# Expert slot records: scatter by accumulate-add onto a zeroed table, with 1-based token numbers and a computed spare row for empty slots

A Trainium2 kernel in raw Bass, reviewed for correctness before it was run.

## The reference

~~~python
import numpy as np
import jax
import jax.numpy as jnp
def _softmax(x, axis=-1):
    return jax.nn.softmax(x, axis=axis)
def _gelu(x):
    return jax.nn.gelu(x, approximate=True)
def _silu(x):
    return jax.nn.silu(x)
def _sigmoid(x):
    return jax.nn.sigmoid(x)
def _layernorm(x, axis=-1, eps=1e-05):
    m = jnp.mean(x, axis=axis, keepdims=True)
    v = jnp.var(x, axis=axis, keepdims=True)
    return (x - m) / jnp.sqrt(v + eps)
def _scatter_add(tgt, idx, src, axis=0):
    return tgt.at[idx].add(src)
def _segment_sum(src, seg, n):
    return jax.ops.segment_sum(src, seg, n)
kernel_name = 'mk_seq_postln_d1_jaxref_r8_aacaab'
def setup_inputs(seed: int=0):
    np.random.seed(seed)
    _w = jnp.asarray
    def _L0_attn_setup():
        import jax, jax.numpy as jnp
        import numpy as np
        NUM_HEADS = 16
        key = jax.random.key(seed)
        x = jax.random.normal(key, (4, 256, 128), dtype=jnp.float32)
        return {'x': x}
    _L0_attn_in = _L0_attn_setup()
    def _L0_ffn_setup():
        import jax, jax.numpy as jnp
        import numpy as np
        E, K, NG, TG = (64, 8, 8, 4)
        CAP = 128
        SCALE = 2.5
        def _route(x_flat, gate_weight, e_bias):
            T = x_flat.shape[0]
            logits = x_flat.astype(jnp.float32) @ gate_weight.astype(jnp.float32).T
            scores = jax.nn.sigmoid(logits)
            sfc = scores + e_bias[None, :]
            group_scores = jax.lax.top_k(sfc.reshape(T, NG, E // NG), 2)[0].sum(-1)
            _, gidx = jax.lax.top_k(group_scores, TG)
            gmask = jnp.zeros((T, NG), jnp.float32).at[jnp.arange(T)[:, None], gidx].set(1.0)
            smask = jnp.repeat(gmask, E // NG, axis=1)
            tmp = jnp.where(smask > 0, sfc, 0.0)
            _, topk_idx = jax.lax.top_k(tmp, K)
            topk_w = jnp.take_along_axis(scores, topk_idx, axis=1)
            topk_w = topk_w / (topk_w.sum(-1, keepdims=True) + 1e-20)
            return (topk_idx, topk_w * SCALE)
        def _moe_forward(hidden_states, gate_weight, e_bias, w1, w2, w3, shared_gate, shared_up, shared_down):
            B, S, H = hidden_states.shape
            T = B * S
            x = hidden_states.reshape(T, H)
            topk_idx, topk_w = _route(x, gate_weight, e_bias)
            Sk = T * K
            flat_e = topk_idx.reshape(-1)
            order = jnp.argsort(flat_e)
            sorted_e = flat_e[order]
            counts = jax.ops.segment_sum(jnp.ones((Sk,), jnp.int32), flat_e, num_segments=E)
            offsets = jnp.cumsum(counts) - counts
            pos = jnp.arange(Sk) - offsets[sorted_e]
            tok_sorted = x[order // K]
            xe = jnp.zeros((E, CAP, H), x.dtype).at[sorted_e, pos].set(tok_sorted, mode='drop')
            h = jax.nn.silu(jnp.einsum('ech,efh->ecf', xe, w1)) * jnp.einsum('ech,efh->ecf', xe, w3)
            ye = jnp.einsum('ecf,ehf->ech', h, w2)
            pos_c = jnp.minimum(pos, CAP - 1)
            vals = ye[sorted_e, pos_c]
            vals = jnp.where((pos < CAP)[:, None], vals, 0.0)
            flat_w = topk_w.reshape(-1)[order].astype(vals.dtype)
            flat_t = (jnp.arange(Sk) // K)[order]
            out = jax.ops.segment_sum(vals * flat_w[:, None], flat_t, num_segments=T)
            shared = jax.nn.silu(x @ shared_gate.T) * (x @ shared_up.T) @ shared_down.T
            return (out + shared).reshape(B, S, H)
        key = jax.random.key(seed)
        ks = jax.random.split(key, 9)
        B, S, H, F = (1, 256, 128, 64)
        bound = 1.0 / 32.0
        return {'hidden_states': jax.random.normal(ks[0], (B, S, H), jnp.float32), 'gate_weight': jax.random.uniform(ks[1], (E, H), jnp.float32, -bound, bound), 'e_bias': jnp.zeros((E,), jnp.float32), 'w1': jax.random.normal(ks[2], (E, F, H), jnp.float32) * 0.02, 'w2': jax.random.normal(ks[3], (E, H, F), jnp.float32) * 0.02, 'w3': jax.random.normal(ks[4], (E, F, H), jnp.float32) * 0.02, 'shared_gate': jax.random.normal(ks[5], (2 * F, H), jnp.float32) * 0.02, 'shared_up': jax.random.normal(ks[6], (2 * F, H), jnp.float32) * 0.02, 'shared_down': jax.random.normal(ks[7], (H, 2 * F), jnp.float32) * 0.02}
    _L0_ffn_in = _L0_ffn_setup()
    _d = {'L0_attn_x': _L0_attn_in['x'], 'L0_ffn_gate_weight': _L0_ffn_in['gate_weight'], 'L0_ffn_e_bias': _L0_ffn_in['e_bias'], 'L0_ffn_w1': _L0_ffn_in['w1'], 'L0_ffn_w2': _L0_ffn_in['w2'], 'L0_ffn_w3': _L0_ffn_in['w3'], 'L0_ffn_shared_gate': _L0_ffn_in['shared_gate'], 'L0_ffn_shared_up': _L0_ffn_in['shared_up'], 'L0_ffn_shared_down': _L0_ffn_in['shared_down']}
    _x0 = _d['L0_attn_x']
    _d['L0_attn_x'] = jax.random.normal(jax.random.fold_in(jax.random.key(seed), 1), (8, 512, 128), dtype=_x0.dtype)
    del _x0
    return _d
def reference(L0_attn_x, L0_ffn_gate_weight, L0_ffn_e_bias, L0_ffn_w1, L0_ffn_w2, L0_ffn_w3, L0_ffn_shared_gate, L0_ffn_shared_up, L0_ffn_shared_down):
    def _L0_attn_ref(x):
        import jax, jax.numpy as jnp
        import numpy as np
        NUM_HEADS = 16
        B, T, D = x.shape
        H = NUM_HEADS
        hd = D // H
        xh = x.reshape(B, T, H, hd)
        x_centered = xh - jnp.mean(xh, axis=1, keepdims=True)
        corr = jnp.einsum('bthd,bThd->bhtT', x_centered, x_centered)
        corr = jax.nn.softmax(corr, axis=-1)
        out = jnp.einsum('bhtT,bThd->bthd', corr, xh)
        return out.reshape(B, T, D)
    def _L0_ffn_ref(hidden_states, gate_weight, e_bias, w1, w2, w3, shared_gate, shared_up, shared_down):
        import jax, jax.numpy as jnp
        import numpy as np
        E, K, NG, TG = (64, 8, 8, 4)
        CAP = 128
        SCALE = 2.5
        def _route(x_flat, gate_weight, e_bias):
            T = x_flat.shape[0]
            logits = x_flat.astype(jnp.float32) @ gate_weight.astype(jnp.float32).T
            scores = jax.nn.sigmoid(logits)
            sfc = scores + e_bias[None, :]
            group_scores = jax.lax.top_k(sfc.reshape(T, NG, E // NG), 2)[0].sum(-1)
            _, gidx = jax.lax.top_k(group_scores, TG)
            gmask = jnp.zeros((T, NG), jnp.float32).at[jnp.arange(T)[:, None], gidx].set(1.0)
            smask = jnp.repeat(gmask, E // NG, axis=1)
            tmp = jnp.where(smask > 0, sfc, 0.0)
            _, topk_idx = jax.lax.top_k(tmp, K)
            topk_w = jnp.take_along_axis(scores, topk_idx, axis=1)
            topk_w = topk_w / (topk_w.sum(-1, keepdims=True) + 1e-20)
            return (topk_idx, topk_w * SCALE)
        def _moe_forward(hidden_states, gate_weight, e_bias, w1, w2, w3, shared_gate, shared_up, shared_down):
            B, S, H = hidden_states.shape
            T = B * S
            x = hidden_states.reshape(T, H)
            topk_idx, topk_w = _route(x, gate_weight, e_bias)
            Sk = T * K
            flat_e = topk_idx.reshape(-1)
            order = jnp.argsort(flat_e)
            sorted_e = flat_e[order]
            counts = jax.ops.segment_sum(jnp.ones((Sk,), jnp.int32), flat_e, num_segments=E)
            offsets = jnp.cumsum(counts) - counts
            pos = jnp.arange(Sk) - offsets[sorted_e]
            tok_sorted = x[order // K]
            xe = jnp.zeros((E, CAP, H), x.dtype).at[sorted_e, pos].set(tok_sorted, mode='drop')
            h = jax.nn.silu(jnp.einsum('ech,efh->ecf', xe, w1)) * jnp.einsum('ech,efh->ecf', xe, w3)
            ye = jnp.einsum('ecf,ehf->ech', h, w2)
            pos_c = jnp.minimum(pos, CAP - 1)
            vals = ye[sorted_e, pos_c]
            vals = jnp.where((pos < CAP)[:, None], vals, 0.0)
            flat_w = topk_w.reshape(-1)[order].astype(vals.dtype)
            flat_t = (jnp.arange(Sk) // K)[order]
            out = jax.ops.segment_sum(vals * flat_w[:, None], flat_t, num_segments=T)
            shared = jax.nn.silu(x @ shared_gate.T) * (x @ shared_up.T) @ shared_down.T
            return (out + shared).reshape(B, S, H)
        return _moe_forward(hidden_states, gate_weight, e_bias, w1, w2, w3, shared_gate, shared_up, shared_down)
    x = L0_attn_x
    x = _layernorm(x + _L0_attn_ref(x), axis=-1)
    x = _layernorm(x + _L0_ffn_ref(x, L0_ffn_gate_weight, L0_ffn_e_bias, L0_ffn_w1, L0_ffn_w2, L0_ffn_w3, L0_ffn_shared_gate, L0_ffn_shared_up, L0_ffn_shared_down), axis=-1)
    return x
_drawn_inputs = setup_inputs
def setup_inputs(seed=0):
    import zlib
    import numpy as np
    out = dict(_drawn_inputs(seed))
    spreads = {'L0_ffn_e_bias': (0.0, 0.8)}
    factors = {'L0_ffn_gate_weight': 8.0,
     'L0_ffn_w1': 8.0,
     'L0_ffn_w2': 8.0,
     'L0_ffn_w3': 8.0,
     'L0_ffn_shared_gate': 8.0,
     'L0_ffn_shared_up': 8.0,
     'L0_ffn_shared_down': 8.0}
    for name, (base, spread) in spreads.items():
        noise = np.random.default_rng([zlib.crc32(name.encode()), seed]).standard_normal(out[name].shape)
        drawn = base * np.exp(spread * noise) if base else spread * noise
        out[name] = jnp.asarray(drawn.astype(out[name].dtype))
    for name, factor in factors.items():
        out[name] = (out[name] * factor).astype(out[name].dtype)
    return out
~~~

## The kernel before

This version passed the check below.

Parts that the change does not touch are left out, as marked.

~~~python
from contextlib import ExitStack
import concourse.bass as bass
from concourse import mybir
ALU = mybir.AluOpType
ACT = mybir.ActivationFunctionType
AX = mybir.AxisListType
F32 = mybir.dt.float32
BF16 = mybir.dt.bfloat16
I32 = mybir.dt.int32
U32 = mybir.dt.uint32
P = 128
BATCHES, TOKENS, DIM = 8, 512, 128
HEADS = 16
HD = DIM // HEADS
TILES = TOKENS // P
VCOLS = HD + 1
PARTS = 3
ROWS = 6 * HD
HEAD_ROWS = 64
SHIFT_LIMIT = 60.0
EXPERTS, TOP, GROUPS, TOP_GROUPS = 64, 8, 8, 4
PER_GROUP = EXPERTS // GROUPS
CAP = 128
SLOTS = EXPERTS * CAP
FF = 64
SCALE = 2.5
NORM_EPS = 1e-5
ALL_TOKENS = BATCHES * TOKENS
REC = DIM + EXPERTS + 1
W_COL, TOK_COL = DIM, DIM + EXPERTS
SUMS = 3
ACC_ROWS = ALL_TOKENS + CAP
GROUP_OF = 4
STEPS = EXPERTS // GROUP_OF
BELOW_ALL = -1e30
LARGEST_LOG = 1e19
QUAD = 4
QUADS = HEADS // QUAD
UNITS = 2 * QUADS
SLOTS_PER_BATCH = 2 * UNITS
CHUNKS = 2 * HEADS
BANK = {"mean": 1, "lr0": 0, "lr1": 1, "xt": 0, "gate": 1, "logits": 0, "up": 0, "lr2": 1, "down": 0, "lr3": 1,
        "pos": 0, "lr4": 1, "totals": 0, "lr5": 1, "lr6": 0, "lr7": 1}
SLOT_OF = {"mean": 0, "lr0": 3, "lr1": 4, "xt": 5, "logits": 6, "gate": 6, "up": 7, "lr2": 9, "down": 9, "lr3": 11,
           "pos": 12, "lr4": 13, "totals": 13, "lr5": 14, "lr6": 15, "lr7": 15}
NORM_SLOT, X1T_SLOT, EXP_SLOT, SIGMOID_SLOT = 3, 5, 6, 7
ACT_TAKES = {3: 11, 6: 15}
COPY_SLOT = {0: 7, 1: 10, 2: 14, 3: 2}
TURN_SLOT = {0: 8, 1: 10, 2: 14, 3: 2}
PREP_JOBS = ["mean"] + [f"lr{j}" for j in range(8)]
POST_JOBS = ["xt", "logits", "gate", "up", "down", "pos", "totals"]
WEIGHT_JOBS = EXPERTS // 4 + EXPERTS // 8
PHASES = {"prologue": ["mean"], "first": PREP_JOBS, "mid": list(SLOT_OF), "last": POST_JOBS, "epilogue": POST_JOBS}
RUNS = {"prologue": 1, "first": 1, "mid": BATCHES - 2, "last": 1, "epilogue": 1}
PREP_STEPS = ["high", "rest", "middle", "low", "r24", "r40", "l0", "l24", "l40",
              "square", "norms", "largest", "slow", "neg_small", "shift"]
POST_STEPS = (["y"] + [f"stats{i}" for i in range(4)] + [f"moments{i}" for i in range(4)]
# ... lines 58 to 63 left out
ACT_POST_STEPS = ["log", "rstd0", "exp_gate", "gate_log", "gate_sigmoid"]
SUM_STEPS = ["half", "y"] + [f"stats{i}" for i in range(4)] + [f"moments{i}" for i in range(4)]
SCALE_STEPS = ["minus_mean", "veps", "r2", "vr2", "corr", "rstd", "offset"]
def post_norm_block(nc, x, gate_w, e_bias, w1, w2, w3, s_gate, s_up, s_down, out):
    with ExitStack() as ctx:
        def sb(name, shape, dt=F32):
            return ctx.enter_context(nc.sbuf_tensor(name, shape, dt))
        def psum(name, shape, dt=F32):
            return ctx.enter_context(nc.psum_tensor(name, shape, dt))
        def sem(name):
            return ctx.enter_context(nc.semaphore(name))
        records = nc.dram_tensor("records", (SLOTS, REC), F32, kind="Internal").ap()
        sums = [nc.dram_tensor(f"sums{j}", (ACC_ROWS, DIM), F32, kind="Internal").ap() for j in range(SUMS)]
        ident = sb("ident", [P, P])
        ident_b = sb("ident_b", [P, P], BF16)
        mean_w = sb("mean_w", [P, P])
        before_b = sb("before_b", [P, P], BF16)
        ones_b = sb("ones_b", [P, P], BF16)
        lower = sb("lower", [P, GROUPS, GROUPS])
        slot_base_i = sb("slot_base_i", [P, EXPERTS], I32)
        slot_base = sb("slot_base", [P, EXPERTS])
        token_i = sb("token_i", [P, TILES], I32)
        token = sb("token", [P, TILES])
        eps = sb("eps", [P, 1])
        blank_i = sb("blank_i", [P, 1], I32)
        blank = sb("blank", [P, REC])
        bias = sb("bias", [P, EXPERTS])
        small_w = sb("small_w", [P, 4, P])
        small_T = sb("small_T", [P, 4, P])
        large = sb("large", [P, 2 * EXPERTS * P])
        w13 = large[:, 0:EXPERTS * P].rearrange("p (e c) -> p e c", c=P)
        w2n = sb("w2n", [P, EXPERTS, FF])
        X = sb("X", [P, BATCHES * TILES * DIM])
        V = sb("V", [P, TILES, HEADS, VCOLS])
        centred = sb("centred", [P, 3, TILES * DIM])
        xc, rest, square = (centred[:, k, :] for k in range(3))
        norms = sb("norms", [P, TILES * HEADS])
        largest = sb("largest", [P, 1])
        largest_all = sb("largest_all", [P, 1])
        slow_flag = sb("slow_flag", [P, BATCHES], I32)
        neg_small = sb("neg_small", [P, 1])
        shift = sb("shift", [P, BATCHES])
        shift_now = sb("shift_now", [P, 1])
        AK = sb("AK", [P, TILES, HEADS, HEAD_ROWS], BF16)
        AQ = sb("AQ", [P, TILES, HEADS, HEAD_ROWS], BF16)
        LR = sb("LR", [P, HEADS // 2, 2, TOKENS], BF16)
        E = large[:, EXPERTS * P:].rearrange("p (u i k t) -> p u i k t", u=2, i=QUAD, k=2)
        OT = sb("OT", [P, TOKENS])
        rden = sb("rden", [P, TILES, QUAD])
        O = sb("O", [P, TILES, DIM])
# ... lines 114 to 156 left out
        best = sb("best", [P, TILES, 8])
        recs = [sb(f"rec{k}", [P, TILES, REC]) for k in range(2)]
        indices = [sb(f"index{k}", [P, TILES * 8], U32) for k in range(2)]
        Z = sb("Z", [P, BATCHES * TILES * DIM])
        w2bd = large[:, EXPERTS * P:].rearrange("p (r c) -> p r c", c=2 * DIM)
        free_f32 = AK[:, :, :, :].rearrange("p a b c -> p (a b c)").bitcast(F32)
        slots_flat = X[:, 0:4 * GROUP_OF * REC]
        slots_in = X[:, 0:4 * GROUP_OF * REC].rearrange("p (s r) -> p s r", s=4)
        eh = X[:, 4 * GROUP_OF * REC:4 * GROUP_OF * REC + 2 * GROUP_OF * FF].rearrange(
            "p (s i f) -> p s i f", s=2, i=GROUP_OF)
        xeT = free_f32[:, 0:2 * GROUP_OF * CAP].rearrange("p (s c) -> p s c", s=2)
        h = free_f32[:, 8 * CAP:8 * CAP + 8 * FF].rearrange("p (s f) -> p s f", s=2)
        ehT = free_f32[:, 8 * CAP + 8 * FF:12 * CAP + 8 * FF].rearrange("p (s c) -> p s c", s=2)
        ye = centred[:, 0:2, :].rearrange("p s (i d) -> p s i d", i=GROUP_OF)
        weight = sb("weight", [P, 4, GROUP_OF])
        number = sb("number", [P, 4, GROUP_OF])
        target = sb("target", [P, 2, GROUP_OF], U32)
        last_stats = sb("last_stats", [P, 2, TILES, 6])
        last_moments = sb("last_moments", [P, 2, TILES, 2])
# ... lines 176 to 188 left out
        def adds_before(j, s):
            return len(range(j, GROUP_OF * s, SUMS))
        S = psum("S", [P, 4, 512])
        PV = [psum(f"PV{o}", [P, 512]) for o in range(2)]
        M = [psum(f"M{o}", [P, 512]) for o in range(2)]
        Mb = [m[:, :].bitcast(BF16) for m in M]
        setup = sem("setup")
        constants = sem("constants")
        x_loaded = sem("x_loaded")
        small_loaded = sem("small_loaded")
        small_turned = sem("small_turned")
        small_ready = sem("small_ready")
        weights_loaded = sem("weights_loaded")
        records_blank = sem("records_blank")
# ... lines 203 to 214 left out
        first_taken = [sem(f"first_taken{o}") for o in range(2)]
        pv_recip = sem("pv_recip")
        pv_read = sem("pv_read")
        v_built = sem("v_built")
        shift_taken = sem("shift_taken")
        row_scored = sem("row_scored")
        row_read = sem("row_read")
        row_parts = sem("row_parts")
        post = sem("post")
        act_post = sem("act_post")
        scattered = [sem(f"scattered{k}") for k in range(2)]
        record = sem("record")
        w2_cleared = sem("w2_cleared")
        slots_loaded = [sem(f"slots_loaded{j}") for j in range(4)]
        x_turned = sem("x_turned")
        x_copied = sem("x_copied")
        up_done = sem("up_done")
        exp_up = sem("exp_up")
        silu = sem("silu")
        sigmoid = sem("sigmoid")
        h_turned = sem("h_turned")
        h_copied = sem("h_copied")
        down_done = sem("down_done")
        weighted = sem("weighted")
        taken = sem("taken")
        added = [sem(f"added{j}") for j in range(SUMS)]
        parts_loaded = [sem(f"parts_loaded{q}") for q in range(BATCHES)]
        summed = sem("summed")
        last_scaled = sem("last_scaled")
        normed_done = sem("normed_done")
        act_fin = sem("act_fin")
        stored = sem("stored")
        carrier = sem("carrier")
        block = ctx.enter_context(nc.Block())
        def wait(eng, s, value):
            if isinstance(value, int):
                if value > 0:
                    eng.wait_ge(s, value)
            else:
                eng.wait_ge(s, value)
                eng.sem_inc(carrier, 1)
        class Steps:
            def __init__(self, eng, s, names, base):
                self.eng, self.s, self.names, self.base, self.order = eng, s, names, base, 0
            def step(self, name, ins):
                assert self.names[self.order] == name, (self.names[self.order], name)
                self.order += 1
                ins.then_inc(self.s, 1)
            def after(self, name):
                wait_next(self.eng, self.s, self.base + self.names.index(name) + 1)
            def after_alone(self, name):
                wait(self.eng, self.s, self.base + self.names.index(name) + 1)
        def wait_next(eng, s, value):
            if not isinstance(value, int) or value > 0:
# ... lines 269 to 306 left out
        SETUP = 16
        @block.sync
        def _(sp):
            for q in range(BATCHES):
# ... lines 311 to 314 left out
                if q == 0:
# ... lines 316 to 319 left out
                    sp.dma_start(bias[:, :], e_bias.rearrange("(a e) -> a e", a=1).to_broadcast([P, EXPERTS])
                                 ).then_inc(small_loaded, 16)
            sp.wait_ge(setup, SETUP)
            sp.wait_ge(small_ready, 3)
            sp.dma_start(records.rearrange("(e c) r -> c e r", c=CAP),
                         blank[:, :].unsqueeze(1).to_broadcast([P, EXPERTS, REC])).then_inc(records_blank, 16)
            for j in range(1, SUMS):
                sp.dma_start(sums[j].rearrange("(p r) d -> p r d", p=P),
                             blank[:, 0:DIM].unsqueeze(1).to_broadcast([P, ACC_ROWS // P, DIM])
                             ).then_inc(dram_blank, 16)
            sp.dma_start(sums[0][ALL_TOKENS:ACC_ROWS, :], blank[:, 0:DIM]).then_inc(dram_blank, 16)
            sp.dma_start(w13[0:FF, :, :], w1.rearrange("e f h -> f e h")).then_inc(weights_loaded, 16)
            sp.dma_start(w13[FF:P, :, :], w3.rearrange("e f h -> f e h")).then_inc(weights_loaded, 16)
# ... lines 333 to 338 left out
            for k in range(2):
                sp.wait_ge(scattered[k], 16 * BATCHES // 2 * TILES * TOP)
            def load_slots(s, u):
                if not isinstance(s, int) or s >= 4:
                    wait(sp, x_turned, s - 3)
                    wait(sp, taken, s - 3)
                sp.dma_start(slots_in[:, u, :].rearrange("p (i r) -> p i r", i=GROUP_OF),
                             records[bass.ds(s * GROUP_OF * CAP, GROUP_OF * CAP), :].rearrange("(i c) r -> c i r", c=CAP)
                             ).then_inc(slots_loaded[u], 16)
            for s in range(4):
# ... lines 349 to 361 left out
                    load_part(q, j, parts_loaded[q])
            for q in range(BATCHES):
                sp.wait_ge(normed_done, q + 1)
                sp.dma_start(out[q].rearrange("(i p) d -> p i d", p=P),
                             normed(q).rearrange("p (i d) -> p i d", i=TILES)).then_inc(stored, 16)
            sp.wait_ge(stored, 16 * BATCHES)
        @block.gpsimd
        def _(pool):
            last_slot = pool.to_reg(SLOTS - 1)
            last_row = pool.to_reg(ACC_ROWS - 1)
            def fill(t, value):
                nc.gpsimd.memset(t, value).then_inc(setup, 1)
            fill(mean_w[:, :], 1.0 / TOKENS)
            fill(ident[:, :], 0.0)
            fill(ident_b[:, :], 0.0)
            fill(ones_b[:, :], 1.0)
            fill(before_b[:, :], 1.0)
            fill(lower[:, :, :], 1.0)
            fill(AQ[:, :, :, ROWS:HEAD_ROWS], 0.0)
            fill(AK[:, :, :, ROWS:ROWS + PARTS], 1.0)
            fill(AK[:, :, :, ROWS + PARTS:HEAD_ROWS], 0.0)
            fill(V[:, :, :, HD:VCOLS], 1.0)
            fill(count[:, :], 0.0)
            fill(eps[:, :], NORM_EPS)
            fill(blank[:, 0:TOK_COL], 0.0)
            nc.gpsimd.iota(slot_base_i[:, :], [[-CAP, EXPERTS]], base=SLOTS, channel_multiplier=0).then_inc(setup, 1)
            nc.gpsimd.iota(token_i[:, :], [[P, TILES]], base=0, channel_multiplier=1).then_inc(setup, 1)
            nc.gpsimd.iota(blank_i[:, :], [[0, 1]], base=ALL_TOKENS, channel_multiplier=1).then_inc(setup, 1)
            pool.wait_ge(setup, SETUP)
            for t in (ident, ident_b):
                nc.gpsimd.affine_select(out=t[:, :], in_=t[:, :], compare_op=ALU.not_equal, fill=1.0, base=0,
                                        pattern=[[-1, P]], channel_multiplier=1).then_inc(constants, 1)
            nc.gpsimd.affine_select(out=before_b[:, :], in_=before_b[:, :], compare_op=ALU.is_gt, fill=0.0, base=0,
                                    pattern=[[1, P]], channel_multiplier=-1).then_inc(constants, 1)
            nc.gpsimd.affine_select(out=lower[:, :, :], in_=lower[:, :, :], compare_op=ALU.is_gt, fill=0.0, base=0,
                                    pattern=[[1, GROUPS], [-1, GROUPS]], channel_multiplier=0).then_inc(constants, 1)
            def reduce_all(q):
                wait(pool, prep, prep_at(q, "largest"))
                nc.gpsimd.partition_all_reduce(largest_all[:, :], largest[:, :], P, bass.bass_isa.ReduceOp.max
                                               ).then_inc(all_reduced, 1)
            def scatter(p):
                rec, index = record_of(p)
                wait(pool, post, post_at(p, "x1_3"))
                wait(pool, scattered[p % 2], scatters_before(p))
                if not last_of_all(p):
                    nc.gpsimd.tensor_copy(rec[:, :, 0:DIM], x1[:, :, :]).then_inc(record, 1)
                nc.gpsimd.tensor_copy(rec[:, :, TOK_COL], token[:, :]).then_inc(record, 1)
                wait(pool, record, 3 * p + 3)
                nc.gpsimd.tensor_scalar(token[:, :], token[:, :], float(TOKENS), None, ALU.add).then_inc(record, 1)
                wait(pool, record, 3 * p + 4)
                wait(pool, post, post_at(p, "index"))
                for i in range(TILES):
                    for k in range(TOP):
                        pool.indirect_dma_start(
                            records, bass.IndirectOffsetOnAxis(ap=index[:, i * TOP + k:i * TOP + k + 1], axis=0),
                            rec[:, i, :], None, bounds_check=last_slot, oob_is_err=False).then_inc(scattered[p % 2], 16)
            def batch(phase, b):
                if phase != "last":
                    reduce_all(b + 1)
                if phase != "first":
                    scatter(b - 1)
            reduce_all(0)
            pool.wait_ge(records_blank, 16)
            pool.wait_ge(small_ready, 3)
            pool.sem_inc(record, 1)
            iterations(pool, batch)
            scatter(BATCHES - 1)
            pool.wait_ge(dram_blank, 16 * (SUMS + BATCHES))
            def add_rows(s, u):
                wait(pool, weighted, s + 1)
                for i in range(GROUP_OF):
                    n = GROUP_OF * s + i
                    wait(pool, added[n % SUMS], 16 * (n // SUMS))
                    pool.indirect_dma_start(
                        sums[n % SUMS], bass.IndirectOffsetOnAxis(ap=target[:, u, i:i + 1], axis=0),
                        ye[:, u, i, :], None, bounds_check=last_row, oob_is_err=True,
                        compute_op=ALU.add).then_inc(added[n % SUMS], 16)
            for s in range(STEPS):
                add_rows(s, s % 2)
            def scales(q, u):
                g = nc.gpsimd
                t = Steps(pool, last_scaled, SCALE_STEPS, q * len(SCALE_STEPS))
                wait(pool, summed, sum_at(q, "moments3"))
                if q >= 2:
                    wait(pool, normed_done, q - 1)
                    wait(pool, last_scaled, scale_at(q - 2, "offset"))
                t.step("minus_mean", g.tensor_scalar(minus_mean[:, u, :], last_moments[:, u, :, 0], -1.0, None, ALU.mult))
                t.step("veps", g.tensor_scalar(last_veps[:, u, :], last_moments[:, u, :, 1], NORM_EPS, None, ALU.add))
                wait(pool, act_fin, 2 * q + 2)
                t.step("r2", g.tensor_tensor(last_r2[:, u, :], last_rstd0[:, u, :], last_rstd0[:, u, :], ALU.mult))
                t.after("r2")
                t.step("vr2", g.tensor_tensor(last_r2[:, u, :], last_r2[:, u, :], last_veps[:, u, :], ALU.mult))
                t.after_alone("vr2")
                t.step("corr", g.tensor_scalar(last_r2[:, u, :], last_r2[:, u, :], -0.5, 1.5, ALU.mult, ALU.add))
                t.after("corr")
                t.step("rstd", g.tensor_tensor(last_rstd[:, u, :], last_r2[:, u, :], last_rstd0[:, u, :], ALU.mult))
                t.after("rstd")
                t.step("offset", g.tensor_tensor(last_offset[:, u, :], minus_mean[:, u, :], last_rstd[:, u, :], ALU.mult))
            for q in range(BATCHES):
                scales(q, q % 2)
        @block.tensor
        def _(pe):
# ... lines 464 to 514 left out
            def positions(phase, b, p):
                wait_next(pe, post, post_at(p, "maskb"))
                m = begin(phase, b, "pos")
                for i in range(TILES):
                    o = M[m][:, i * EXPERTS:(i + 1) * EXPERTS]
                    mm = pe.matmul(o, before_b[:, :], mask_b[:, i, :], start=True, stop=i == 0)
                    for k in range(i):
                        mm = pe.matmul(o, ones_b[:, :], mask_b[:, k, :], start=False, stop=k == i - 1)
                mm.then_inc(written[m], 1)
            def totals(phase, b, p):
# ... lines 525 to 590 left out
            def batch(phase, b):
# ... lines 592 to 595 left out
                for slot in range(SLOTS_PER_BATCH):
# ... lines 597 to 610 left out
                    for name, at in SLOT_OF.items():
                        if at == slot and name in PHASES[phase] and name != "mean":
                            run_job(phase, b, name)
            pe.wait_ge(setup, 1)
            mean("prologue", 0, 0)
            pe.wait_ge(constants, 4)
            pe.wait_ge(setup, SETUP)
            pe.wait_ge(prep, prep_at(0, "l40"))
            for j in range(HEADS // 2):
# ... lines 620 to 628 left out
            for o in range(2):
                pe.wait_ge(first_taken[o], 4)
            pe.wait_ge(small_ready, 5)
            iterations(pe, batch)
            for half in range(2):
# ... lines 634 to 704 left out
        def _(act):
# ... lines 706 to 783 left out
            nc.scalar.preload_act_table_set("natural_log_exp_and_others")
            act.wait_ge(setup, SETUP)
            act.wait_ge(banks_clear, 2)
            for j in range(1, HEADS // 2, 2):
# ... lines 788 to 794 left out
            act.wait_ge(post, post_at(BATCHES - 1, "x1_3"))
            act.wait_ge(scattered[(BATCHES - 1) % 2], scatters_before(BATCHES - 1))
            nc.scalar.copy(record_of(BATCHES - 1)[0][:, :, 0:DIM], x1[:, :, :]).then_inc(record, 1)
            exp_gate("epilogue", BATCHES, BATCHES - 1)
# ... lines 799 to 863 left out
        def _(dve):
# ... lines 865 to 882 left out
            def leave(b, g):
# ... lines 884 to 889 left out
                v.tensor_tensor(dst, src[:, :, :, 0:HD], rden[:, :, :].unsqueeze(3).to_broadcast([P, TILES, QUAD, HD]),
                                ALU.mult).then_inc(pv_read, 1)
            def row_maxima(b):
                flag = dve.value_load(slow_flag[0:1, bass.ds(b, 1)], min_val=0, max_val=1)
# ... lines 894 to 981 left out
            def post_shared_h(phase, b, p, t):
                wait(dve, act_post, act_post_at(p, "gate_sigmoid"))
                bank, n = job(phase, b, "gate")
                v.tensor_tensor(sg[:, :], M[bank][:, :], eg[:, :], ALU.mult).then_inc(read[bank], 1)
                wait(dve, read[bank], n + 1)
                bank, n = job(phase, b, "up")
                wait_next(dve, written[bank], n + 1)
                v.tensor_tensor(hT[:, :], M[bank][:, :], sg[:, :], ALU.mult).then_inc(read[bank], 1)
            def post_scores(phase, b, p, t):
                bank, n = job(phase, b, "logits")
                wait_next(dve, read[bank], n + 1)
                t.step("s1", v.tensor_scalar(scores[:, :], el[:, :], 1.0, None, ALU.add))
                t.after("s1")
                t.step("scores", v.reciprocal(scores[:, :], scores[:, :]))
            def post_groups(p, t):
                t.after("scores")
                ie = lambda a: a[:, :].rearrange("p (i e) -> p i e", i=TILES)
                t.step("sfc", v.tensor_tensor(ie(sfc), ie(scores), bias[:, :].unsqueeze(1).to_broadcast([P, TILES, EXPERTS]),
                                              ALU.add))
                t.after("sfc")
                s8 = sfc[:, :].rearrange("p (g e) -> p g e", e=PER_GROUP)
# ... lines 1003 to 1016 left out
                t.after("lo1")
                t.step("gs", v.tensor_tensor(gs[:, :, :].rearrange("p i g -> p (i g)"), hi1[:, :], lo1[:, :], ALU.add))
                t.after("gs")
                full = [P, TILES, GROUPS, GROUPS]
# ... lines 1021 to 1025 left out
                t.step("geL", v.tensor_tensor(ge[:, :, :, :], ge[:, :, :, :], lower[:, :, :].unsqueeze(1).to_broadcast(full),
                                              ALU.mult))
                t.after("geL")
                t.step("beats", v.tensor_tensor(gt[:, :, :, :], ge[:, :, :, :], gt[:, :, :, :], ALU.max))
                t.after("beats")
                t.step("rank", v.tensor_reduce(rank[:, :], gt[:, :, :, :].rearrange("p i a c -> p (i a) c"), AX.X, ALU.add))
                t.after("rank")
                t.step("keep", v.tensor_scalar(keep[:, :], rank[:, :], float(TOP_GROUPS), None, ALU.is_lt))
                t.after("keep")
                t.step("tmp", v.tensor_tensor(tmp[:, :].rearrange("p (g e) -> p g e", e=PER_GROUP), s8,
                                              keep[:, :].unsqueeze(2).to_broadcast([P, TILES * GROUPS, PER_GROUP]), ALU.mult))
            def post_top(p, t):
                ie = lambda a: a[:, :].rearrange("p (i e) -> p i e", i=TILES)
                t.after("tmp")
                t.step("tmp0", v.tensor_scalar(tmp[:, :], tmp[:, :], 0.0, None, ALU.add))
                t.after_alone("tmp0")
                for i in range(TILES):
# ... lines 1043 to 1050 left out
            def post_shared_out(phase, b, p):
                bank, n = job(phase, b, "down")
                wait_next(dve, written[bank], n + 1)
                v.tensor_tensor(tokens_of(Z, p), M[bank][:, :], x1[:, :, :].rearrange("p i d -> p (i d)"), ALU.add
                                ).then_inc(read[bank], 1)
            def post_record(p, t):
                ie = lambda a: a[:, :].rearrange("p (i e) -> p i e", i=TILES)
                t.step("wsel", v.tensor_tensor(wsel[:, :], mask[:, :], scores[:, :], ALU.mult))
                t.after("wsel")
                t.step("wsum", v.tensor_reduce(wsum[:, :], ie(wsel), AX.X, ALU.add))
                t.after("wsum")
                t.step("wsum2", v.tensor_scalar(wsum[:, :], wsum[:, :], 1e-20, 1.0 / SCALE, ALU.add, ALU.mult))
                t.after("wsum2")
                t.step("wrec", v.reciprocal(wsum[:, :], wsum[:, :]))
                t.after("wrec")
                rec, _ = record_of(p)
                wait_next(dve, scattered[p % 2], scatters_before(p))
                t.step("recw", v.tensor_tensor(rec[:, :, W_COL:W_COL + EXPERTS], ie(scores),
                                               wsum[:, :].unsqueeze(2).to_broadcast([P, TILES, EXPERTS]), ALU.mult))
            def post_pos(phase, b, p, t):
                bank, n = job(phase, b, "pos")
                ie = lambda a: a[:, :].rearrange("p (i e) -> p i e", i=TILES)
                wait_next(dve, written[bank], n + 1)
                v.tensor_tensor(ie(pos), M[bank][:, 0:TILES * EXPERTS].rearrange("p (i e) -> p i e", i=TILES),
                                count[:, :].unsqueeze(1).to_broadcast([P, TILES, EXPERTS]), ALU.add).then_inc(read[bank], 1)
                wait_next(dve, read[bank], n + 1)
                t.step("kept", v.scalar_tensor_tensor(kept[:, :], pos[:, :], float(CAP), mask[:, :], ALU.is_lt, ALU.mult))
                t.step("room", v.tensor_tensor(ie(key), slot_base[:, :].unsqueeze(1).to_broadcast([P, TILES, EXPERTS]),
                                               ie(pos), ALU.subtract))
                t.after("room")
                t.step("key", v.tensor_tensor(key[:, :], key[:, :], kept[:, :], ALU.mult))
                t.after_alone("key")
                for i in range(TILES):
# ... lines 1084 to 1086 left out
                t.step("index", v.tensor_scalar(index[:, :], best[:, :, :].rearrange("p i k -> p (i k)"), -1.0,
                                                float(SLOTS), ALU.mult, ALU.add))
            def post_totals(phase, b, p):
                bank, n = job(phase, b, "totals")
                wait_next(dve, written[bank], n + 1)
                v.tensor_tensor(count[:, :], M[bank][:, 0:EXPERTS], count[:, :], ALU.add).then_inc(read[bank], 1)
            def batch(phase, b):
                p, q = b - 1, b + 1
# ... lines 1095 to 1132 left out
                if with_prep:
                    take_turned(phase, b, 5)
                    prep_shift(q, w.step, w.after)
                leave(b, 2)
                if with_prep:
                    take_turned(phase, b, 7)
                    assert w.order == len(PREP_STEPS)
                if with_post:
                    assert t.order == len(POST_STEPS)
            v.memset(PV[0][:, :], 0.0).then_inc(banks_clear, 1)
            v.memset(PV[1][:, :], 0.0).then_inc(banks_clear, 1)
            w = Steps(dve, prep, PREP_STEPS, 0)
            prep_parts("prologue", 0, 0, w.step, w.after)
            prep_rows(w.step, w.after)
            prep_norms(w.step, w.after)
            for j in range(0, HEADS // 2, 2):
                dve.wait_ge(first_turned, j + 1)
                v.tensor_copy(LR[:, j, :, :].rearrange("p a t -> p (a t)"), S[:, j % 4, :].bitcast(BF16)
                              ).then_inc(first_taken[0], 1)
            prep_shift(0, w.step, w.after)
            dve.wait_ge(setup, SETUP)
            dve.wait_ge(constants, 4)
            v.tensor_copy(slot_base[:, :], slot_base_i[:, :]).then_inc(small_ready, 1)
            v.tensor_copy(token[:, :], token_i[:, :]).then_inc(small_ready, 1)
            v.tensor_copy(blank[:, TOK_COL:REC], blank_i[:, :]).then_inc(small_ready, 1)
            dve.wait_ge(small_turned, 1)
            v.tensor_copy(small_T[:, 0, 0:EXPERTS], PV[1][:, 0:EXPERTS]).then_inc(small_ready, 1)
            v.tensor_copy(small_T[:, 1:4, :], PV[1][:, P:4 * P].rearrange("p (a c) -> p a c", a=3)).then_inc(small_ready, 1)
            dve.wait_ge(small_loaded, 16 * 5)
            dve.wait_ge(small_ready, 5)
            iterations(dve, batch)
            p = BATCHES - 1
            t = Steps(dve, post, POST_STEPS, p * len(POST_STEPS))
            leave(p, QUADS - 1)
            wait(dve, pv_read, QUADS * BATCHES)
            post_norm(p, t)
            post_x1(p, t)
            post_shared("epilogue", BATCHES, p, t)
            post_scores("epilogue", BATCHES, p, t)
            post_shared_h("epilogue", BATCHES, p, t)
            post_groups(p, t)
            post_top(p, t)
            post_shared_out("epilogue", BATCHES, p)
            post_record(p, t)
            post_pos("epilogue", BATCHES, p, t)
            post_totals("epilogue", BATCHES, p)
            v.memset(w2bd, 0.0).then_inc(w2_cleared, 1)
            dve.wait_ge(w2_cleared, 1)
            for n in range(0, WEIGHT_JOBS, 2):
# ... lines 1182 to 1189 left out
            def add_one(s, u):
                e = eh[:, u % 2, :, :]
                wait_next(dve, exp_up, s + 1)
                v.tensor_scalar(e, e, LARGEST_LOG, 1.0, ALU.min, ALU.add).then_inc(silu, 1)
            def silu_step(s, u):
                up_ = S[:, 2 + u % 2, :].rearrange("p (i c) -> p i c", i=GROUP_OF)
                e = eh[:, u % 2, :, :]
                wait(dve, sigmoid, 2 * s + 2)
                if not isinstance(s, int) or s >= 2:
                    wait_next(dve, h_turned, s - 1)
                v.tensor_tensor(e, up_[:, :, 0:FF], e, ALU.mult).then_inc(silu, 1)
                wait_next(dve, silu, 3 * s + 2)
                v.tensor_tensor(h[:, u % 2, :].rearrange("p (i f) -> p i f", i=GROUP_OF), up_[:, :, FF:2 * FF], e,
                                ALU.mult).then_inc(silu, 1)
            def copy_h(s, u):
                wait(dve, h_turned, s + 1)
                if not isinstance(s, int) or s >= 2:
                    wait_next(dve, down_done, s - 1)
                v.tensor_copy(ehT[:, u % 2, :], PV[u % 2][:, 0:2 * CAP]).then_inc(h_copied, 1)
            def take_weights(s, u):
                wait(dve, slots_loaded[u % 4], loads_of(s, u))
                if not isinstance(s, int) or s >= 4:
                    wait(dve, weighted, s - 3)
                v.tensor_copy(weight[:, u % 4, :], slots_flat[:, bass.ds((u % 4) * GROUP_OF * REC + W_COL + GROUP_OF * s,
                                                                        GROUP_OF, step=REC + 1)])
                v.tensor_copy(number[:, u % 4, :], slots_in[:, u % 4, TOK_COL::REC]).then_inc(taken, 1)
            def weigh_step(s, u):
                wait(dve, down_done, s + 1)
                wait(dve, taken, s + 1)
                if s >= 2:
                    for j in range(SUMS):
                        wait(dve, added[j], 16 * adds_before(j, s - 1))
                v.tensor_copy(target[:, u % 2, :], number[:, u % 4, :])
                for i in range(GROUP_OF):
                    last = v.tensor_scalar(ye[:, u % 2, i, :], M[u % 2][:, i * DIM:(i + 1) * DIM],
                                           weight[:, u % 4, i:i + 1], None, ALU.mult)
                last.then_inc(weighted, 1)
            def step(s, u):
                whole = not isinstance(s, int)
                if whole or s < STEPS:
                    take_weights(s, u)
                if whole or 0 <= s - 1 < STEPS:
                    add_one(s - 1, u - 1)
                if whole or 0 <= s - 2 < STEPS:
                    copy_h(s - 2, u - 2)
                if whole or 0 <= s - 3 < STEPS:
                    weigh_step(s - 3, u - 3)
                if whole or 0 <= s - 1 < STEPS:
                    silu_step(s - 1, u - 1)
            for s in range(STEPS + 3):
                step(s, s)
            def last_sum(q, u):
                t = Steps(dve, summed, SUM_STEPS, q * len(SUM_STEPS))
                wait(dve, parts_loaded[q], 16 * SUMS)
                t.step("half", v.tensor_tensor(part(q, 0), part(q, 0), part(q, 1), ALU.add))
                t.after("half")
                t.step("y", v.tensor_tensor(part(q, 0), part(q, 0), part(q, 2), ALU.add))
                t.after("y")
                if q >= 2:
# ... lines 1249 to 1256 left out
_INS = ["L0_attn_x", "L0_ffn_gate_weight", "L0_ffn_e_bias", "L0_ffn_w1", "L0_ffn_w2", "L0_ffn_w3",
        "L0_ffn_shared_gate", "L0_ffn_shared_up", "L0_ffn_shared_down"]
def kernel(**inputs):
    import numpy as np
    import concourse.bacc as bacc
    from concourse.bass_utils import run_bass_kernel_spmd
    nc = bacc.Bacc("TRN2", target_bir_lowering=False, num_devices=1)
    arrays, args = {}, []
    for name in _INS:
        a = np.ascontiguousarray(inputs[name])
        arrays[f"{name}_dram"] = a
        args.append(nc.dram_tensor(f"{name}_dram", a.shape, mybir.dt.from_np(a.dtype), kind="ExternalInput").ap())
    args.append(nc.dram_tensor("out_dram", (BATCHES, TOKENS, DIM), F32, kind="ExternalOutput").ap())
# ... lines 1270 to 1272 left out
~~~

## The change

The scatter of token records into expert slots becomes an accumulating DMA onto a table of zeros, so the blank record no longer has to carry a spare row number. Token numbers are stored from one, which makes zero in the token column mean an empty slot. When the weighted expert rows are added back, the Vector engine turns a stored number into a row: it subtracts one, and sends an empty slot to its partition's spare row past the last token. A small scratch tile and one semaphore carry the intermediate value.

~~~diff
--- before.py
+++ after.py
@@ -84,9 +84,11 @@
         slot_base = sb("slot_base", [P, EXPERTS])
         token_i = sb("token_i", [P, TILES], I32)
         token = sb("token", [P, TILES])
         eps = sb("eps", [P, 1])
-        blank_i = sb("blank_i", [P, 1], I32)
+        unused_i = sb("unused_i", [P, 1], I32)
+        unused = sb("unused", [P, 1])
+        spare = sb("spare", [P, GROUP_OF])
         blank = sb("blank", [P, REC])
         bias = sb("bias", [P, EXPERTS])
         small_w = sb("small_w", [P, 4, P])
         small_T = sb("small_T", [P, 4, P])
@@ -235,8 +237,9 @@
         h_turned = sem("h_turned")
         h_copied = sem("h_copied")
         down_done = sem("down_done")
         weighted = sem("weighted")
+        spared = sem("spared")
         taken = sem("taken")
         added = [sem(f"added{j}") for j in range(SUMS)]
         parts_loaded = [sem(f"parts_loaded{q}") for q in range(BATCHES)]
         summed = sem("summed")
@@ -382,12 +385,12 @@
             fill(AK[:, :, :, ROWS + PARTS:HEAD_ROWS], 0.0)
             fill(V[:, :, :, HD:VCOLS], 1.0)
             fill(count[:, :], 0.0)
             fill(eps[:, :], NORM_EPS)
-            fill(blank[:, 0:TOK_COL], 0.0)
+            fill(blank[:, :], 0.0)
             nc.gpsimd.iota(slot_base_i[:, :], [[-CAP, EXPERTS]], base=SLOTS, channel_multiplier=0).then_inc(setup, 1)
-            nc.gpsimd.iota(token_i[:, :], [[P, TILES]], base=0, channel_multiplier=1).then_inc(setup, 1)
-            nc.gpsimd.iota(blank_i[:, :], [[0, 1]], base=ALL_TOKENS, channel_multiplier=1).then_inc(setup, 1)
+            nc.gpsimd.iota(token_i[:, :], [[P, TILES]], base=1, channel_multiplier=1).then_inc(setup, 1)
+            nc.gpsimd.iota(unused_i[:, :], [[0, 1]], base=ALL_TOKENS + 1, channel_multiplier=1).then_inc(setup, 1)
             pool.wait_ge(setup, SETUP)
             for t in (ident, ident_b):
                 nc.gpsimd.affine_select(out=t[:, :], in_=t[:, :], compare_op=ALU.not_equal, fill=1.0, base=0,
                                         pattern=[[-1, P]], channel_multiplier=1).then_inc(constants, 1)
@@ -413,9 +416,10 @@
                 for i in range(TILES):
                     for k in range(TOP):
                         pool.indirect_dma_start(
                             records, bass.IndirectOffsetOnAxis(ap=index[:, i * TOP + k:i * TOP + k + 1], axis=0),
-                            rec[:, i, :], None, bounds_check=last_slot, oob_is_err=False).then_inc(scattered[p % 2], 16)
+                            rec[:, i, :], None, bounds_check=last_slot, oob_is_err=False,
+                            compute_op=ALU.add).then_inc(scattered[p % 2], 16)
             def batch(phase, b):
                 if phase != "last":
                     reduce_all(b + 1)
                 if phase != "first":
@@ -1153,9 +1157,9 @@
             dve.wait_ge(setup, SETUP)
             dve.wait_ge(constants, 4)
             v.tensor_copy(slot_base[:, :], slot_base_i[:, :]).then_inc(small_ready, 1)
             v.tensor_copy(token[:, :], token_i[:, :]).then_inc(small_ready, 1)
-            v.tensor_copy(blank[:, TOK_COL:REC], blank_i[:, :]).then_inc(small_ready, 1)
+            v.tensor_copy(unused[:, :], unused_i[:, :]).then_inc(small_ready, 1)
             dve.wait_ge(small_turned, 1)
             v.tensor_copy(small_T[:, 0, 0:EXPERTS], PV[1][:, 0:EXPERTS]).then_inc(small_ready, 1)
             v.tensor_copy(small_T[:, 1:4, :], PV[1][:, P:4 * P].rearrange("p (a c) -> p a c", a=3)).then_inc(small_ready, 1)
             dve.wait_ge(small_loaded, 16 * 5)
@@ -1218,9 +1222,12 @@
                 wait(dve, taken, s + 1)
                 if s >= 2:
                     for j in range(SUMS):
                         wait(dve, added[j], 16 * adds_before(j, s - 1))
-                v.tensor_copy(target[:, u % 2, :], number[:, u % 4, :])
+                v.tensor_scalar(spare[:, :], number[:, u % 4, :], 0.0, unused[:, 0:1], ALU.is_equal, ALU.mult
+                                ).then_inc(spared, 1)
+                wait(dve, spared, s + 1)
+                v.scalar_tensor_tensor(target[:, u % 2, :], number[:, u % 4, :], -1.0, spare[:, :], ALU.add, ALU.add)
                 for i in range(GROUP_OF):
                     last = v.tensor_scalar(ye[:, u % 2, i, :], M[u % 2][:, i * DIM:(i + 1) * DIM],
                                            weight[:, u % 4, i:i + 1], None, ALU.mult)
                 last.then_inc(weighted, 1)
~~~

## The check

The check is the build for the chip, then a run in the instruction-level simulator with its race detector on. The run must end, and the outputs must be finite and agree with the reference within bounds. The ways it can end:

A. it passes
B. a data race: two accesses to the same memory (SBUF, PSUM or DRAM) that nothing orders, a PSUM bank conflict among them
C. a semaphore race: a wait that different increments can meet, or an increment or clear that is not ordered with a wait and can change what the wait sees
D. deadlock or hang: instructions wait on each other for ever, whether the build finds the cycle, the simulator stops, or the run times out
E. NaN or inf turns up in an output or on the way
F. wrong values: finite, but they differ from the reference by more than the check allows
G. a read of memory that was never written or still holds another tile's data, or an access out of bounds
H. the build refuses the kernel: no space, an operand or instruction that the hardware rules do not allow, or a check of the builder such as low-precision accumulation
I. the chip stops the program with an error

## The review, before the run

**Arithmetic of the row number.** `token_i` now has base 1, so a record of batch p, tile i, partition c stores 512p + 128i + c + 1, at most 4096. A used slot gives `spare` = 0 and target = number - 1, the old token. An empty slot gives `spare` = 4097 + c, and 0 - 1 + 4097 + c = 4096 + c. That is at most 4223 = `ACC_ROWS - 1`, so `oob_is_err=True` in `add_rows` is not hit. All values are exact in fp32. The operand order of `scalar_tensor_tensor` matches the existing "kept" step.

**Accumulating onto `records`.** Adding gives the same record as writing only if each slot starts at zero and is hit once.
- `fill(blank[:, :], 0.0)` covers all 193 columns, and the broadcast DMA covers all 8192 rows.
- The sync engine waits for `setup` 16 before that DMA, and the pool has `pool.wait_ge(records_blank, 16)` before its first scatter.
- A slot is `CAP*e + pos`, with `pos` carried over batches by `count`, so no two tokens share one.
- A dropped choice has key 0 and index 8192, above `last_slot`, and is skipped.
- `scatter` runs for p = 0..6 in the loop and for 7 after it, once each.

Several accumulates are in flight with no wait between them. The Trainium skill (DMA: Bandwidth & Descriptors) says another access of the same bytes can then be lost. The rows are disjoint here, and the plain scatters were already unordered among themselves. A detector that took the whole table as each DMA's footprint should have objected to those too. The final loads still wait for both `scattered` totals, which are unchanged.

**Counts.**
- `setup`: 13 fills and 3 iotas make 16.
- `small_ready`: `slot_base`, `token` and `unused` make 3, and the two `small_T` copies make 5.
- `spared`: one increment per `weigh_step`, waited at s + 1 by its only producer, 16 in all.
- `record` and `scattered` are as before.

**`unused`.** DVE writes it in setup, and `dve.wait_ge(small_ready, 5)` precedes every use.

**`number`.** Written by `take_weights`. `wait(dve, taken, s + 1)` orders both new reads. Its reuse four steps later waits for `weighted` s - 3, and that increment follows both reads.

**`target`.** The new instruction stands where the copy stood, behind the `added` waits and ahead of the instruction that increments `weighted`.

**`spare`, the place deserving least trust.** It has one buffer. Within a step, `spared` orders the write before the read.
- Across steps, the overwrite at s follows the read at s - 1.
- For s = 1..12, `take_weights(s + 3)` waits for `weighted` s, which covers that read.
- For s = 13 and 14, the `silu` wait of `silu_step(14)` and of `silu_step(15)` lies between.
- For s = 15 no semaphore lies between. `down_done` 16 follows `copy_h(15)`, issued before `weigh_step(14)`, and the `added` waits reach only step 13.

That last pair is a write after a read on one engine. The skill's VectorE page says the next op does not start until the pipe empties, and its stale cases are reads after writes. The pair is safe on the machine. It remains a risk if the detector demands a semaphore even for this order.

**Empty slots.** The weight column is zero and the gathered x is zero, so finite zeros go to the spare rows, one per partition.

**Build.** About 20 more bytes per partition and one more semaphore. `tensor_scalar` mixes an immediate with a `[P, 1]` fp32 pointer; the skill's page on DVE scalar operands describes an immediate beside another scalar. Rows of 193 fp32 elements are below the inline adder's 2048-element limit. DVE already writes U32 outputs from fp32 inputs.

**Numerics.** Adding a record to 0.0 changes no value that matters. The rest of the computation is untouched.

Chances: A 66%, B 19%, C 1%, D 1%, E 1%, F 5%, G 2%, H 4%, I 1%.

Forecast: A

## The result

The version failed with a data race.

~~~text
RaceCondition: Single-core race (core 0)
WRITE(spare) without proper synchronization with prior op READ(spare) which is DVE instruction #996, but this WRITE is only synchronized with DVE instructions through #995.
Prior Instruction I-8673 : DVE TensorScalarPtr wait:S[spared]>=15 out=[dt.uint32@target_set:[[8, 128], [1, 4]]] in=[dt.float32@number_set+8:[[16, 128], [1, 4]], -1, dt.float32@spare_set:[[4, 128], [1, 4]]] op0=AluOpType.add reverse0=False op1=AluOpType.add reverse1=False apply_transpose=False is_tensor_scalar_addr=False is_scalar_tensor_tensor=True is_tensor_tensor_scan=False negate_second_output=False 
Current Instruction I-8683 : DVE TensorScalarPtr wait:S[added2]>=288 out=[dt.float32@spare_set:[[4, 128], [1, 4]]] in=[dt.float32@number_set+12:[[16, 128], [1, 4]], 0, dt.float32@unused_set:[[1, 128], [1, 1]]] op0=AluOpType.is_equal reverse0=False op1=AluOpType.mult reverse1=False apply_transpose=False is_tensor_scalar_addr=False is_scalar_tensor_tensor=False is_tensor_tensor_scan=False negate_second_output=False  update:S[spared]++1
~~~

## The repair

A later version passed the same check. Against the failing version:

~~~diff
--- before.py
+++ after.py
@@ -1217,22 +1217,24 @@
                 v.tensor_copy(weight[:, u % 4, :], slots_flat[:, bass.ds((u % 4) * GROUP_OF * REC + W_COL + GROUP_OF * s,
                                                                         GROUP_OF, step=REC + 1)])
                 v.tensor_copy(number[:, u % 4, :], slots_in[:, u % 4, TOK_COL::REC]).then_inc(taken, 1)
             def weigh_step(s, u):
                 wait(dve, down_done, s + 1)
                 wait(dve, taken, s + 1)
                 if s >= 2:
                     for j in range(SUMS):
                         wait(dve, added[j], 16 * adds_before(j, s - 1))
+                wait(dve, spared, 2 * s)
                 v.tensor_scalar(spare[:, :], number[:, u % 4, :], 0.0, unused[:, 0:1], ALU.is_equal, ALU.mult
                                 ).then_inc(spared, 1)
-                wait(dve, spared, s + 1)
-                v.scalar_tensor_tensor(target[:, u % 2, :], number[:, u % 4, :], -1.0, spare[:, :], ALU.add, ALU.add)
+                wait(dve, spared, 2 * s + 1)
+                v.scalar_tensor_tensor(target[:, u % 2, :], number[:, u % 4, :], -1.0, spare[:, :], ALU.add, ALU.add
+                                       ).then_inc(spared, 1)
                 for i in range(GROUP_OF):
                     last = v.tensor_scalar(ye[:, u % 2, i, :], M[u % 2][:, i * DIM:(i + 1) * DIM],
                                            weight[:, u % 4, i:i + 1], None, ALU.mult)
                 last.then_inc(weighted, 1)
             def step(s, u):
                 whole = not isinstance(s, int)
                 if whole or s < STEPS:
                     take_weights(s, u)
                 if whole or 0 <= s - 1 < STEPS:
~~~

## Why

The fault is that `spare` has one buffer and nothing orders its write at s = 15 after its read at s = 14. These are the lines:

`v.tensor_scalar(spare[:, :], number[:, u % 4, :], 0.0, unused[:, 0:1], ALU.is_equal, ALU.mult).then_inc(spared, 1)`
`wait(dve, spared, s + 1)`
`v.scalar_tensor_tensor(target[:, u % 2, :], number[:, u % 4, :], -1.0, spare[:, :], ALU.add, ALU.add)`

The wait orders the read after the write of the same step. The read increments nothing, so the write of the next step cannot wait for it directly. It is ordered only if some other wait of the Vector engine that depends, directly or through another engine, on a later Vector instruction happens to lie between.

The message fixes the trips. The prior instruction waits for `spared` 15 = s + 1, so s = 14. It reads `number` at element 8 of a 16-element row, which is slot 2 = 14 % 4. The current instruction reads at element 12, slot 3 = 15 % 4. Its wait is `added2` 288 = 16 × 18, and `adds_before(2, 14)` counts 2, 5, ..., 53, which is 18. So it is s = 15.

Nothing closes the gap between these two:
- Step 17 of the unrolled loop runs `copy_h(15)` and `weigh_step(14)`. Step 18 runs `weigh_step(15)` alone. `take_weights`, `add_one` and `silu_step` are past their range.
- `down_done` 16, by its name, depends on `copy_h(15)`, which comes before `weigh_step(14)`. The Tensor engine's lines are left out, but the message shows that it brings no later Vector instruction with it.
- `taken` 16 was met earlier still, at step 15.
- The `added` waits cover additions n below 56, that is steps 0 to 13, and `add_rows(13)` waits for `weighted` 14, which `weigh_step(13)` raises, and for earlier additions.

The newest Vector instruction known to be complete is therefore the one that the prior instruction itself waited for, the `spare` write of s = 14. That fits "only synchronized with DVE instructions through #995", one short of the read, #996.

Earlier pairs are covered by accident. For s = 1 to 12, `take_weights(s + 3)` runs first in the same step and waits for `weighted` s. For s = 13 and 14, the `silu` wait inside `silu_step(14)` and `silu_step(15)` comes after the earlier read. The pipeline's drain at the end removes both.

In the repair, `.then_inc(spared, 1)` on the `scalar_tensor_tensor` gives the read a completion signal, and `wait(dve, spared, 2 * s)` before the write consumes it. Each step now adds two, so 2 * s means that the write and the read of every earlier step are complete. At s = 0 the `wait` helper emits nothing. The change from `s + 1` to `2 * s + 1` is forced by the second increment: with the old value, the wait at s = 1 would be for 2, already met before that step's write. Every changed line serves the one fault, and the order added is real.

The repaired version passed with nothing else changed. So the accumulating scatter, the zeroed table, the 1-based numbers and the spare-row arithmetic all hold under this check. A single `wait(dve, weighted, s)` before the write should also do, since `weighted` is raised after the read; not run.

## On a chip

Harm is unlikely: in code order four `ye` instructions lie between the read and the overwrite on the same in-order queue. The Trainium skill (VectorE: DVE Perf Modes) says that a Vector instruction can start before the earlier one has finished unless it is held, but its measured stale cases are reads after writes, and one instruction between removed them. No write after read of this kind was run on a chip, so this rests on that page and on the code.

## The review in hindsight

The review found the exact pair: "For s = 15 no semaphore lies between." It named the cause and still chose A, with B at 19%.

The step that went wrong is "The pair is safe on the machine. It remains a risk if the detector demands a semaphore even for this order." It answered whether the chip would misbehave, while the check was a race detector. It left open whether queue order on one engine counts, though the code suggests an answer.

In `take_weights`, `wait(dve, weighted, s - 3)` makes the Vector engine wait on its own increment before it overwrites `weight` and `number`. In the printed code those two are written and read only by that engine. That wait guards a write after a read on one engine. The review even cited it: "Its reuse four steps later waits for `weighted` s - 3". `scales` does likewise on the Pool engine with `wait(pool, last_scaled, scale_at(q - 2, "offset"))`.

The statement that "the next op does not start until the pipe empties" also dropped the page's qualification that an instruction which is not held starts earlier.

The repaired run shows no fault in the rest of the review: the row arithmetic, the disjoint accumulates and the counts other than `spared`, which the repair changed, are as they were and passed this check.

## What to carry to other kernels

When a scratch tile is added to a loop, check two orders: each read after its write, and each write after the last read of the trip before, even when both are on one engine. This race detector did not accept queue order alone between these two Vector instructions, so the read must be covered by an increment that is waited for, directly or through another engine, or by an explicit drain, before the next write. Check the drain trips of a software pipeline separately, because waits in stages that have run out may have been the only cover. Waits that a kernel makes on its own engine's semaphore before it reuses a buffer suggest the discipline that new buffers need.
